# A change to a kernel

A Trainium2 kernel in raw Bass. Each change is traced through the code before it is run; then its result is given, and at the end why.

## The inputs

From the reference program:

~~~python
kernel_name = 'mk_recurrent_d1_jaxref_r4_f577cb'
_drawn_inputs = setup_inputs
def setup_inputs(seed: int=0):
    np.random.seed(seed)
    _w = jnp.asarray
    def _L0_attn_setup():
        import jax, jax.numpy as jnp
        import numpy as np
        NUM_HEADS = 16
        key = jax.random.key(seed)
        ks = jax.random.split(key, 5)
        B, S, H = (2, 512, 256)
        scale = 0.02
        return {'x': jax.random.normal(ks[0], (B, S, H), dtype=jnp.float32), 'w_qkv': jax.random.normal(ks[1], (H, 3 * H), dtype=jnp.float32) * scale, 'b_qkv': jax.random.normal(ks[2], (3 * H,), dtype=jnp.float32) * scale, 'w_out': jax.random.normal(ks[3], (H, H), dtype=jnp.float32) * scale, 'b_out': jax.random.normal(ks[4], (H,), dtype=jnp.float32) * scale}
    _L0_attn_in = _L0_attn_setup()
    def _L0_ffn_setup():
        import jax, jax.numpy as jnp
        import numpy as np
        import math
        D_IN = 256
        FEATURES = (1024, 1024, 256)
        BATCH, SEQ = (8, 512)
        def _conn_dense(kernel_bool, x):
            w = jnp.where(kernel_bool, jnp.float32(1.0), jnp.float32(-1.0))
            return x @ w
        key = jax.random.key(seed)
        kx, kk0, kk1, kk2 = jax.random.split(key, 4)
        x = jax.random.normal(kx, (BATCH, SEQ, D_IN), dtype=jnp.float32)
        k0 = jax.random.randint(kk0, (2 * D_IN, FEATURES[0]), 0, 2).astype(jnp.bool_)
        k1 = jax.random.randint(kk1, (FEATURES[0], FEATURES[1]), 0, 2).astype(jnp.bool_)
        k2 = jax.random.randint(kk2, (FEATURES[1], FEATURES[2]), 0, 2).astype(jnp.bool_)
        s0 = jnp.asarray(1.0 / math.sqrt(2 * D_IN), dtype=jnp.float32)
        s1 = jnp.asarray(1.0 / math.sqrt(FEATURES[0]), dtype=jnp.float32)
        s2 = jnp.asarray(1.0 / math.sqrt(FEATURES[1]), dtype=jnp.float32)
        return {'x': x, 'k0': k0, 'k1': k1, 'k2': k2, 's0': s0, 's1': s1, 's2': s2}
    _L0_ffn_in = _L0_ffn_setup()
    _d = {'L0_attn_x': _L0_attn_in['x'], 'L0_attn_w_qkv': _L0_attn_in['w_qkv'], 'L0_attn_b_qkv': _L0_attn_in['b_qkv'], 'L0_attn_w_out': _L0_attn_in['w_out'], 'L0_attn_b_out': _L0_attn_in['b_out'], 'L0_ffn_k0': _L0_ffn_in['k0'], 'L0_ffn_k1': _L0_ffn_in['k1'], 'L0_ffn_k2': _L0_ffn_in['k2'], 'L0_ffn_s0': _L0_ffn_in['s0'], 'L0_ffn_s1': _L0_ffn_in['s1'], 'L0_ffn_s2': _L0_ffn_in['s2']}
    _x0 = _d['L0_attn_x']
    _d['L0_attn_x'] = jax.random.normal(jax.random.fold_in(jax.random.key(seed), 1), (4, 2048, 256), dtype=_x0.dtype)
    del _x0
    return _d
def setup_inputs(seed=0):
    import zlib
    import numpy as np
    out = dict(_drawn_inputs(seed))
    spreads = {}
    factors = {'L0_attn_w_qkv': 6.412,
     'L0_attn_b_qkv': 6.394,
     'L0_attn_w_out': 4.859,
     'L0_attn_b_out': 5.461}
    for name, (base, spread) in spreads.items():
        noise = np.random.default_rng([zlib.crc32(name.encode()), seed]).standard_normal(out[name].shape)
        drawn = base * np.exp(spread * noise) if base else spread * noise
        out[name] = jnp.asarray(drawn.astype(out[name].dtype))
    for name, factor in factors.items():
        out[name] = (out[name] * factor).astype(out[name].dtype)
    return out
~~~

## The kernel

This version passes the check below. Parts that the changes do not touch are left out, as marked.

~~~python
from contextlib import ExitStack
import numpy as np
import concourse.bass as bass
from concourse import mybir
F32 = mybir.dt.float32
F32R = mybir.dt.float32r
U8 = mybir.dt.uint8
ALU = mybir.AluOpType
ACT = mybir.ActivationFunctionType
AX_X = mybir.AxisListType.X
P = 128
B, S, H = 4, 2048, 256
HEADS, HD = 16, 16
EPS = 1e-5
F0 = 1024
CHUNK = 512
TT = CHUNK // P
NCHUNK = B * S // CHUNK
CPB = S // CHUNK
KH = H // P
KF = F0 // P
GH = 4
NG = HEADS // GH
GROUPS = B * NG
GW = GH * HD
VW = 32
DMA = 16
HI, LO = 0, 1
SPLIT = 2
Q_PARTS = (HI, HI, LO)
K_PARTS = (HI, LO, HI)
PARTS = len(Q_PARTS)
DEPTH = HD * PARTS
DEPTH_MAX = DEPTH + SPLIT
HALF = P // 2
HALVES = 2
PAIRS = GH // HALVES
PIECE = 256
PIECES = B * S // PIECE
PPC = CHUNK // PIECE
FPU = 2
USES = KF // FPU
K_SLOTS = CPB + 2
LOADED_EARLY = (3, 2)
COMPUTING = 4
def k_slot(kc, par):
    return kc if kc < 2 else 2 * kc - 2 + par
class Scratch:
    def __init__(self, nc):
        self.qk = nc.dram_tensor("qk_parts", [2, B, CPB, H, SPLIT, CHUNK], F32, kind="Internal").ap()
        self.v = nc.dram_tensor("v_plain", [NCHUNK, P, TT, H], F32, kind="Internal").ap()
        self.xT = nc.dram_tensor("xn_T", [NCHUNK, P, KH, CHUNK], F32, kind="Internal").ap()
        self.gate = nc.dram_tensor("gate", [NCHUNK, P, TT, H], F32, kind="Internal").ap()
        self.oT = nc.dram_tensor("heads_T", [NCHUNK, H, CHUNK], F32, kind="Internal").ap()
        self.sums = nc.dram_tensor("sums", [NCHUNK, HEADS, CHUNK], F32, kind="Internal").ap()
        self.inv = nc.dram_tensor("inv_sums", [NCHUNK, HEADS, CHUNK], F32, kind="Internal").ap()
class Kept:
    def __init__(self, nc, ctx):
        def sb(name, shape, dt=F32):
            return ctx.enter_context(nc.sbuf_tensor("k_" + name, shape, dt))
# ... lines 61 to 71 left out
        self.q_loaded = [ctx.enter_context(nc.semaphore(f"k_q_loaded{c}")) for c in range(CPB)]
        self.k_loaded = [ctx.enter_context(nc.semaphore(f"k_k_loaded{c}")) for c in range(CPB)]
        self.x_loaded = ctx.enter_context(nc.semaphore("k_x_loaded"))
        self.qk_stored, self.v_stored, self.xT_stored = (
            [ctx.enter_context(nc.semaphore(f"k_{name}{n}")) for n in range(2)] for name in ("qk", "v", "xT"))
        self.through = ctx.enter_context(nc.semaphore("k_through"))
        self.stored = ctx.enter_context(nc.semaphore("k_stored"))
def load_parts(sp, scratch, w, dst, parts, g, c, done):
    b, gg = g // NG, g % NG
    for r, part in enumerate(parts):
        src = scratch.qk[w, b, c, gg * GW:(gg + 1) * GW, part]
        src = src.rearrange("(p j d) n -> j d p n", j=HALVES, d=HD)
        for j in range(HALVES):
            row = j * HALF + r * HD
            sp.dma_start(dst[row:row + HD].bitcast(F32), src[j]).then_inc(done, DMA)
def normalise_and_project(nc, block, x, w_qkv, b_qkv, k0, k1, k2, s0, s1, s2, scratch, kept):
    LN_STEPS = 3
    FIRST_LOADS = 2
    VU = TT // 2
    with ExitStack() as ctx:
        def sb(name, shape, dt=F32):
            return ctx.enter_context(nc.sbuf_tensor("a_" + name, shape, dt))
        def pb(name, shape):
            return ctx.enter_context(nc.psum_tensor("a_" + name, shape, F32))
        def sem(name):
            return ctx.enter_context(nc.semaphore("a_" + name))
# ... lines 98 to 147 left out
        QK_STORES = 2 * KH
        x_t = x.rearrange("b s h -> (b s) h")
        def over_chunks(chunk):
            for i in range(NCHUNK):
                chunk(i, i // 2, i % 2, NCHUNK - 1 - i)
        @block.sync
        def _(sp):
            def load_x(j, par):
                src = x_t[j * CHUNK:(j + 1) * CHUNK, :].rearrange("(t p) h -> p t h", p=P)
                sp.dma_start(xs[par][:], src).then_inc(x_loaded[par], DMA)
# ... lines 158 to 164 left out
            def store_xT(j, par):
                sp.wait_ge(xT_copied, (j + 1) * KH)
                sp.dma_start(scratch.xT[j], xT[par][:]).then_inc(xT_stored[par], DMA)
# ... lines 168 to 215 left out
            def turn(j, par):
                pe.wait_ge(xn_ready, (j + 1) * TT)
                if j > 0:
                    pe.wait_ge(xT_copied, j * KH)
                for ft in range(KH):
                    for t in range(TT):
                        mm = pe.transpose(turned[:, ft, t * P:(t + 1) * P], xs[par][:, t, ft * P:(ft + 1) * P],
                                          kept.identity[:])
                    mm.then_inc(turned_ready, 1)
# ... lines 225 to 261 left out
            def std_of(j):
                act.wait_ge(var_ready, j + 1)
                act.activation(std[:], var[:], ACT.Sqrt).then_inc(std_ready, 1)
            def copy_high(j, par):
                for ft in range(KH):
                    act.wait_ge(turned_ready, j * KH + ft + 1)
                    act.activation(xT_hi[par][:, ft, :], turned[:, ft, :], ACT.Copy).then_inc(xT_high, 1)
            def copy_whole(j, half, par):
                act.wait_ge(xT_stored[par], (half + 1) * DMA)
                for ft in range(KH):
                    act.wait_ge(xT_low, j * KH + ft + 1)
                    act.activation(xT[par][:, ft, :], turned[:, ft, :], ACT.Copy).then_inc(xT_copied, 1)
# ... lines 274 to 311 left out
            act.wait_ge(consts, 3)
            act.wait_ge(biases_loaded, DMA)
            over_chunks(chunk)
            act.wait_ge(v_done, (NCHUNK + 1) * VU)
            act.wait_ge(w_ready, KF + 2 + KH)
            act.sem_inc(kept.through, 1)
        @block.vector
        def _(dve):
            dve.sem_inc(qk_low, 2 * KH)
            def statistics(j, half, par, tokens):
                if tokens[0] == 0:
                    dve.wait_ge(x_loaded[par], (half + 1) * DMA)
                for t in tokens:
                    dve.bn_stats(stats[:, t, :], xs[par][:, t, :]).then_inc(ln_stat, 1)
            def variance(j):
                dve.wait_ge(ln_stat, (j + 1) * TT)
                dve.sem_inc(waited, 1)
                for t in range(TT):
                    dve.bn_aggr(mean_var[:, t, :], stats[:, t, :]).then_inc(ln_aggr, 1)
                dve.wait_ge(ln_aggr, (j + 1) * TT)
                dve.tensor_scalar(var[:], mean_var[:, :, 1], EPS, None, ALU.add).then_inc(var_ready, 1)
            def deviation(j):
                at = j * LN_STEPS
                dve.wait_ge(std_ready, j + 1)
                dve.reciprocal(inv[:], std[:]).then_inc(ln_step, 1)
                dve.wait_ge(ln_step, at + 1)
                dve.tensor_tensor(newton[:], var[:], inv[:], ALU.mult).then_inc(ln_step, 1)
                dve.wait_ge(ln_step, at + 2)
                dve.tensor_tensor(newton[:], newton[:], std[:], ALU.add).then_inc(ln_step, 1)
                dve.wait_ge(ln_step, at + 3)
                dve.reciprocal(inv[:], newton[:]).then_inc(rstd_ready, 1)
                dve.wait_ge(rstd_ready, 2 * j + 1)
                dve.tensor_scalar(rstd[:], inv[:], 2.0, None, ALU.mult).then_inc(rstd_ready, 1)
            def scaled(j, par, tokens):
                dve.wait_ge(rstd_ready, 2 * j + 2)
                for t in tokens:
                    dve.tensor_scalar(xs[par][:, t, :], xs[par][:, t, :], mean_var[:, t, 0:1], rstd[:, t:t + 1],
                                      ALU.subtract, ALU.mult).then_inc(xn_ready, 1)
            def split_x(j, par):
                for ft in range(KH):
                    dve.wait_ge(xT_high, j * KH + ft + 1)
                    dve.tensor_tensor(xT_lo[par][:, ft, :], turned[:, ft, :], xT_hi[par][:, ft, :].bitcast(F32),
                                      ALU.subtract).then_inc(xT_low, 1)
            def chunk(i, half, par, left):
                def low(m):
                    dve.wait_ge(qk_high, i * 2 * KH + m + 1)
                    dve.scalar_tensor_tensor(qk_parts[par][:, m, LO, :], qk_ps[:, m], bqk[:, m:m + 1],
                                             qk_parts[par][:, m, HI, :].bitcast(F32), ALU.add, ALU.subtract
                                             ).then_inc(qk_low, 1)
                ahead = left > 1
                low(0)
                if ahead:
                    statistics(i + 2, half + 1, par, (0, 1))
                low(1)
                if ahead:
                    statistics(i + 2, half + 1, par, (2, 3))
                low(2)
                if ahead:
                    variance(i + 2)
                low(3)
                if ahead:
                    deviation(i + 2)
                if left:
                    split_x(i + 1, 1 - par)
                if ahead:
                    scaled(i + 2, par, range(TT))
                if KH <= i < 2 * KH:
                    k = i - KH
                    dve.wait_ge(w0_first, k + 1)
                    dve.scalar_tensor_tensor(kept.w0[:, k, :], k0s[:, 1, k, :], -2.0, kept.w0[:, k, :].bitcast(F32),
                                             ALU.mult, ALU.add).then_inc(w_ready, 1)
            for j in range(2):
                statistics(j, 0, j, range(TT))
                variance(j)
                if j == 1:
                    split_x(0, 0)
                deviation(j)
                scaled(j, j, range(TT))
                if j == 0:
                    dve.wait_ge(wqkv_split, 1)
                    dve.tensor_tensor(wqkv_lo[:], wqkv[:], wqkv_hi[:].bitcast(F32), ALU.subtract).then_inc(wqkv_split, 1)
            dve.wait_ge(biases_loaded, DMA)
            dve.wait_ge(scales_loaded, 3 * DMA)
            dve.tensor_scalar(positive[:], scales[:, 0:2], 0.0, None, ALU.is_gt).then_inc(signs, 1)
            dve.tensor_scalar(negative[:], scales[:, 0:2], 0.0, None, ALU.is_lt).then_inc(signs, 1)
            dve.wait_ge(signs, 2)
            dve.tensor_tensor(kept.sign[:], positive[:], negative[:], ALU.subtract).then_inc(signs, 1)
            dve.wait_ge(signs, 3)
            dve.tensor_tensor(kept.gate_scale[:, 0:2], scales[:, 0:2], kept.sign[:], ALU.mult).then_inc(signs, 1)
            dve.wait_ge(signs, 4)
            dve.tensor_tensor(kept.gate_scale[:, 2:3], kept.gate_scale[:, 0:1], kept.gate_scale[:, 1:2],
                              ALU.mult).then_inc(signs, 1)
            dve.wait_ge(signs, 5)
            dve.tensor_scalar(kept.gate_scale[:, 2:3], kept.gate_scale[:, 2:3], scales[:, 2:3], 4.0, ALU.mult,
                              ALU.mult).then_inc(signs, 1)
            dve.wait_ge(signs, 6)
            dve.tensor_scalar(kept.gate_scale[:, 3:4], kept.gate_scale[:, 2:3], -1.0, None, ALU.mult).then_inc(signs, 1)
            over_chunks(chunk)
            dve.wait_ge(qk_low, (NCHUNK + 1) * 2 * KH)
            dve.sem_inc(kept.through, 1)
KB = S // P
P_SLOTS = 4
U_SLOTS = 2
SIG_PARTS = 8
PV_LAG, M_LEAD = 2, 21
LEAD, CATCH_UP = 14, 40
FINISH = 9
BANKS = 7
def main_steps():
    out = []
    for c in reversed(range(CPB)):
        first = TT * c
        order = list(range(KB - 1, first + TT - 1, -1)) + [first + 3, first, first + 2, first + 1]
        for n, kb in enumerate(order):
            cols = min(CHUNK, (kb - first + 1) * P)
            out.append((c, kb, cols, n == 0, n == len(order) - 1))
    return out
def max_units():
    return [(pair, ib, kc, max(ib * P, kc * CHUNK))
            for c in reversed(range(CPB)) for kc in range(CPB - 1, c - 1, -1)
            for ib in range(TT * c, TT * (c + 1)) for pair in range(PAIRS)]
STEPS = len(main_steps())
TOTAL = GROUPS * STEPS
def max_step(j):
    if j < LEAD:
        return j - LEAD
    caught_up = CATCH_UP + M_LEAD
    if j < caught_up:
        return int((j - LEAD) * CATCH_UP / (caught_up - LEAD))
    return j - M_LEAD
def pieces_in_order():
    per = PPC * CPB
    last = [PPC * c + k for c in reversed(range(NCHUNK - CPB, NCHUNK)) for k in range(PPC)]
    return list(range(PIECES - per)) + last
def network_uses():
    out = []
    for k in range(PIECES):
        if k == 0:
            out += [("L0", 0, q, 8) for q in range(USES)]
        out += [("L1", k, q, 32) for q in range(USES)]
        if k + 1 < PIECES:
            out += [("L0", k + 1, q, 8) for q in range(USES)]
        out.append(("L2", k, 0, 32))
    return out
COMBINE = (("fetch", 0), ("fetch_heads", 0), ("bias", 2), ("invert", 3), ("spread", 5), ("scale", 7), ("project", 10))
COMBINE_LATE = (("fetch", 0), ("fetch_heads", 0), ("bias", 1), ("invert", 2), ("spread", 3), ("scale", 4),
                ("project", 6))
COMBINE_LAST = COMBINE_LATE[:-1] + (("project", 5),)
def side_events():
    out = [(-LEAD - 1, 3.7, "split_x", 0), (-LEAD - 1, 3.8, "load_bias"), (-LEAD - 1, 3.9, "stored"),
           (4, 1.5, "spread_bias"), (8, 1.0, "fold_bias")]
    for n in range(GROUPS):
        for at, c, what in ((-32, 3, "load_q"), (-31, 3, "load_k"), (-26, 2, "load_q"), (-25, 2, "load_k"),
                            (-14, 1, "load_q"), (-4, 1, "load_k"), (0, 0, "load_q"), (1, 0, "load_k"),
                            (-12, 3, "load_v"), (-8, 2, "load_v"), (-5, 1, "load_v"), (-1, 0, "load_v"),
                            (-9, 3, "place_v"), (-5, 2, "place_v"), (-1, 1, "place_v"), (3, 0, "place_v")):
            if n == 0 and what != "place_v":
                if c in LOADED_EARLY and what != "load_v":
                    continue
                at = min(at, -LEAD - 1)
            out.append((n * STEPS + at, 3.5, what, n, c))
    chunks = [(n * STEPS + 11, n - NG, COMBINE) for n in range(NG, GROUPS - 1)]
    base = (GROUPS - 1) * STEPS
    chunks += [(base, NCHUNK - CPB - 1, COMBINE), (base + 12, NCHUNK - 1, COMBINE_LATE),
               (base + 20, NCHUNK - 2, COMBINE_LATE), (base + 28, NCHUNK - 3, COMBINE_LATE),
               (base + 35, NCHUNK - 4, COMBINE_LAST)]
    for e, (t, i, stages) in enumerate(chunks):
        for n, (what, gap) in enumerate(stages):
            if what in ("bias", "scale", "project"):
                out += [(t + gap + half, 1.0 + 0.001 * n, what, e, i, half) for half in range(2)]
            else:
                out.append((t + gap, 3.7 + 0.001 * n, what, e, i))
    out += [(base + 34, 3.9, "last_weights"), (TOTAL + PV_LAG, 1.0, "last_sums")]
    return out + [(TOTAL + PV_LAG, 2.0 + half, "last_project", half) for half in range(2)]
class Plan:
    STREAM = 2400.0
    ENTER = {"R": 0.207, "F": 0.207, "V": 0.12}
    SEEN, FREED = 0.28, 0.18
    EXP, MAX, MASKED_MAX = (1430.0, 0.119), (960.0, 0.065), (960.0, 0.2)
    ENOUGH = {"F": 5, "V": 4}
    STRETCH, SLACK = 12, 40
    STAY, SOON = 0.25, 0.6
    WAITING = 3
    AHEAD = 2
    def __init__(self):
        self.steps, self.units, self.uses = main_steps(), max_units(), network_uses()
        self.out, self.banks = [], {}
        self.counts, self.last = {"exp": 0, "ring": 0, "f": 0}, {}
        self.clock = {"PE": 0.0, "ACT": 0.0, "DVE": 0.0, "POOL": 0.0}
        self.release = [0.0] * BANKS
        self.mode = None
        self.side = sorted(side_events(), key=lambda e: e[:2])
        self.due = []
        self.scores = self.maxima = self.products = 0
        self.use = self.done = self.split = 0
        self.matmuls = self.begun = 0
        self.needed, self.split_at = {}, []
        self.span = None
        self.probs_at, self.rows_at = {}, {}
        self.turns = []
    def emit(self, what, *args):
        self.out.append((what, *args))
        return len(self.out) - 1
    def reads(self, engine, ready, rate, columns):
        start = max(self.clock[engine], ready + self.SEEN)
        self.clock[engine] = start + rate[1] + columns / rate[0]
        return self.clock[engine] + self.FREED
    def take(self, key, kind):
        bank = min(range(BANKS), key=lambda n: self.release[n])
        self.clock["PE"] = max(self.clock["PE"], self.release[bank])
        self.release[bank] = float("inf")
        self.counts[kind] += 1
        self.banks[key] = (bank, *self.last.get(bank, (None, 0)))
        self.last[bank] = (kind, self.counts[kind])
        return bank
    def enter(self, mode):
        if self.mode != mode:
            self.clock["PE"] += self.ENTER[mode]
            self.mode = mode
    def end_span(self):
        if self.span:
            self.emit("F", *self.span)
            self.span = None
    def step(self):
        if self.scores == 0:
            return min(0, self.maxima // 4 - LEAD)
        if self.scores < 2 * TOTAL:
            return self.scores // 2
        return max(TOTAL, self.products + PV_LAG)
    def later(self, t, place, what, *args):
        self.side.append((t, place, what, *args))
        self.side.sort(key=lambda e: e[:2])
    def beside(self, t):
        while self.side and self.side[0][0] < t:
            _, _, what, *args = self.side.pop(0)
            if what in ("fold_bias", "project", "last_sums", "last_project"):
                self.due.append((what, *args))
            else:
                if what == "fetch" and self.due:
                    self.enter("F")
                    self.whole_array()
                if what in ("bias", "scale", "place_v", "gate"):
                    self.clock["POOL"] += {"bias": 2.5, "scale": 1.3, "place_v": 0.5, "gate": 1.3}[what]
                elif what in ("recip", "invert"):
                    self.clock["DVE"] += 0.48
                self.end_span()
                self.emit(what, *args)
    def whole_array(self):
        while self.turns and self.turns[0][2] <= self.clock["PE"]:
            n, c, _ = self.turns.pop(0)
            self.end_span()
            at = self.emit("negmax", n, c)
            bank = self.take((at, 0), "ring")
            self.clock["PE"] += 0.08
            self.release[bank] = self.reads("DVE", self.clock["PE"], self.MAX, 400)
            self.rows_at[n, c] = self.release[bank] + 4.5
        while self.due:
            self.end_span()
            event = self.due.pop(0)
            at = self.emit(*event)
            bank = self.take((at, 0), "ring")
            self.clock["PE"] += 1.73 if event[0] == "project" else 0.6
            self.release[bank] = self.reads("DVE", self.clock["PE"], self.MAX, 600)
            self.clock["DVE"] += 0.7
    def network_behind(self):
        total = sum(use[3] for use in self.uses)
        lead = 28 * 11
        if self.scores == 0:
            return lead * min(1.0, self.maxima / (4 * LEAD)) - self.matmuls
        return lead + (total - lead) * min(1.0, self.scores / 2 / (TOTAL - FINISH)) - self.matmuls
    def network_from(self):
        if self.use == len(self.uses):
            return float("inf")
        if self.done > 0:
            return 0.0
        kind, k, q, _ = self.uses[self.use]
        start = min(self.release)
        if kind != "L0" and q == 0:
            start = max(start, self.split_at[self.needed[kind, k] - 1])
        return start
    def scores_from(self):
        t = self.scores // 2
        if t == TOTAL or t >= self.products + P_SLOTS:
            return float("inf")
        g, s = divmod(t, STEPS)
        return self.rows_at.get((g, self.steps[s][0]), float("inf"))
    def maxima_from(self):
        if self.maxima == GROUPS * len(self.units):
            return float("inf")
        t = self.scores // 2 + self.AHEAD if self.scores else float("inf")
        return 0.0 if max_step(self.maxima // 2) <= t else float("inf")
    def products_from(self):
        t = self.products
        return self.probs_at[t] if t < self.scores // 2 else float("inf")
    def take_scores(self):
        t, pair = divmod(self.scores, 2)
        g, s = divmod(t, STEPS)
        c, kb, cols, _, _ = self.steps[s]
        at = self.emit("S", g, s, pair)
        taken = [self.take((at, half), "exp") for half in range(HALVES)]
        self.clock["PE"] += cols / self.STREAM
        for bank in taken:
            self.release[bank] = self.reads("ACT", self.clock["PE"], self.EXP, cols)
        self.scores += 1
        if pair == 1:
            self.probs_at[t] = self.release[taken[1]]
            if kb < TT * (c + 1):
                self.emit("mask", g, s)
                self.clock["POOL"] = max(self.clock["POOL"], self.probs_at[t]) + 0.64
                self.probs_at[t] = self.clock["POOL"] + 0.1
    def take_maxima(self):
        n, u = divmod(self.maxima, len(self.units))
        pair, ib, kc, k0 = self.units[u]
        cols = CHUNK - k0 % CHUNK
        at = self.emit("M", n, u)
        taken = [self.take((at, half), "ring") for half in range(HALVES)]
        self.clock["PE"] += cols / self.STREAM
        for bank in taken:
            self.release[bank] = self.reads("DVE", self.clock["PE"], self.MASKED_MAX if kc == ib // TT else self.MAX, cols)
        self.maxima += 1
        if u + 1 == len(self.units) or self.units[u + 1][1] // TT != ib // TT:
            self.emit("neg", n, ib // TT)
            self.clock["DVE"] += 0.25
            self.turns.append((n, ib // TT, self.clock["DVE"] + 0.2))
    def take_products(self):
        g, s = divmod(self.products, STEPS)
        c, _, cols, _, stop = self.steps[s]
        self.emit("PV", g, s)
        self.clock["PE"] += 4 * cols / self.STREAM
        self.products += 1
        if stop:
            self.emit("out", g, c)
            self.clock["ACT"] = max(self.clock["ACT"], self.clock["PE"] + self.SEEN) + 0.5
            self.later(self.step() + 1, 0.0, "keep", g, c)
    def take_network(self, count):
        kind, k, q, total = self.uses[self.use]
        if self.done == 0:
            if kind == "L1" and q in (0, 2) and k + 1 < PIECES:
                self.end_span()
                self.emit("load_x" if q == 0 else "split_x", k + 1)
                self.clock["POOL"] += 0.0 if q == 0 else 1.9
            self.take(("F", self.use), "f")
        bank = self.banks["F", self.use][0]
        count = min(count, total - self.done)
        lo, self.done = self.done, self.done + count
        if self.span:
            lo = self.span[6]
        end = self.done == total
        self.span = (self.use, self.split, self.needed.get((kind, k), 0), k, kind, q, lo, self.done, end)
        self.clock["PE"] += 0.1177 * count
        self.matmuls += count
        if not end:
            return
        self.end_span()
        if kind == "L2":
            self.release[bank] = self.reads("ACT", self.clock["PE"], self.EXP, 1400)
            self.clock["POOL"] = max(self.clock["POOL"], self.release[bank]) + 1.0
            t = self.step()
            per = 2 if k + 1 < PIECES else SIG_PARTS
            for part in range(SIG_PARTS):
                self.later(t + 2 + part // per, 0.3 + 2 * (part % per) / per, "recip", k, part)
            self.later(t + 2 + SIG_PARTS // per, 0.6, "gate", k)
        else:
            if self.split >= U_SLOTS:
                self.clock["ACT"] = max(self.clock["ACT"], self.split_at[self.split - U_SLOTS])
            self.release[bank] = self.reads("ACT", self.clock["PE"], self.EXP, 640)
            self.clock["POOL"] = max(self.clock["POOL"], self.release[bank]) + 1.95
            self.split_at.append(self.clock["POOL"] + 0.1)
            self.split += 1
            self.needed["L1" if kind == "L0" else "L2", k] = self.split
        self.use += 1
        self.done = 0
    def choose(self):
        now = self.clock["PE"]
        rows = min(self.scores_from(), self.maxima_from()) <= now
        pair = sorted(self.release)[1]
        behind = self.network_behind()
        late = behind > 0 and self.scores // 2 > TOTAL - STEPS
        network = self.network_from() <= now and behind > -self.SLACK
        products = self.products_from() <= now
        waiting = self.scores // 2 - self.products
        if self.mode == "R":
            self.begun = self.matmuls
            if rows and pair <= now + self.STAY:
                return "R"
            if products and (waiting >= self.WAITING and not late or not network):
                return "V"
            return "F" if network else "V" if products else None
        free = sum(at <= now + self.SOON for at in self.release)
        if self.mode == "F":
            if network and (self.matmuls - self.begun < self.STRETCH or late):
                return "F"
            if rows and free >= self.ENOUGH["F"]:
                return "R"
            if products and waiting >= self.WAITING:
                return "V"
            if network:
                return "F"
        elif rows and free >= self.ENOUGH["V"]:
            return "R"
        if products:
            return "V"
        if network:
            self.begun = self.matmuls
            return "F"
        return "R" if rows and pair <= now + 0.4 else None
    def wait(self):
        now = self.clock["PE"]
        pair = sorted(self.release)[1]
        coming = [max(at, pair) for at in (self.scores_from(), self.maxima_from())]
        coming += [self.products_from(), self.network_from()] + [at for _, _, at in self.turns]
        if self.network_behind() <= -self.SLACK:
            coming[3] = float("inf")
        coming = [at for at in coming if now < at < float("inf")]
        if coming:
            self.clock["PE"] = min(coming) + 0.001
        else:
            self.SLACK += 8
        self.end_span()
        self.whole_array()
    def made(self):
        self.beside(-LEAD)
        while self.scores < 2 * TOTAL or self.products < TOTAL or self.use < len(self.uses):
            self.beside(self.step())
            kind = self.choose()
            if kind is None:
                self.wait()
                continue
            if kind != "F":
                self.end_span()
            self.enter(kind)
            if kind == "R":
                scores = self.scores_from() <= self.clock["PE"]
                if scores and self.maxima_from() <= self.clock["PE"]:
                    ahead = max_step(self.maxima // 2) - self.scores // 2
                    scores = ahead >= self.AHEAD or ahead > -2 and self.clock["ACT"] <= self.clock["DVE"]
                if scores:
                    self.take_scores()
                else:
                    self.take_maxima()
            elif kind == "V":
                self.take_products()
            else:
                self.whole_array()
                self.take_network(2)
        self.end_span()
        self.beside(float("inf"))
        self.whole_array()
        return self.out, self.banks
def attend_and_combine(nc, block, x, b_qkv, w_out, b_out, out, scratch, kept):
    steps, units = main_steps(), max_units()
    SCORES = STEPS * GH
    diagonal = [s for s, (c, kb, *_) in enumerate(steps) if kb < TT * (c + 1)]
    last_step = [max(s for s in range(STEPS) if steps[s][0] == c) for c in range(CPB)]
    last_key = [max(s for s in range(STEPS) if steps[s][0] == 0 and steps[s][1] // TT == kc) for kc in range(CPB)]
    order, banks = Plan().made()
    pieces = pieces_in_order()
    first_layer = {e[4]: e[1] for e in order if e[0] == "F" and e[5] == "L0" and e[9]}
    ROWS = HALVES * SPLIT
    NROWS = HALVES * PAIRS * TT
    with ExitStack() as ctx:
        def sb(name, shape, dt=F32):
            return ctx.enter_context(nc.sbuf_tensor("b_" + name, shape, dt))
        def pb(name, shape):
            return ctx.enter_context(nc.psum_tensor("b_" + name, shape, F32))
        def sem(name):
            return ctx.enter_context(nc.semaphore("b_" + name))
        identity, mask, kst, vst, qst, xf = kept.identity, kept.mask, kept.kst, kept.vst, kept.qst, kept.xf
        probs = sb("probs", [P, P_SLOTS, GH, CHUNK])
        gate = sb("gate", [P, TT, H])
        xs = sb("xs", [P, TT, H])
        heads_T = sb("heads_T", [P, KH, CHUNK])
        inv = sb("inv", [P, KH, CHUNK])
        v_in = sb("v_in", [P, CPB, TT, GW])
        part_max = [sb(f"part_max{n}", [P, NROWS, CPB]) for n in range(2)]
        neg_max = sb("neg_max", [P, P])
        max_parts = sb("max_parts", [NROWS, SPLIT, P], F32R)
        sums_T = sb("sums_T", [P, CHUNK])
        x_hi = sb("x_hi", [P, KH, PIECE], F32R)
        x_lo = sb("x_lo", [P, KH, PIECE], F32R)
        u = sb("u", [P, U_SLOTS, FPU, PIECE])
        u0_hi = sb("u0_hi", [P, KF, PIECE], F32R)
        u0_lo = sb("u0_lo", [P, KF, PIECE], F32R)
        u1_hi = sb("u1_hi", [P, KF, PIECE], F32R)
        u1_lo = sb("u1_lo", [P, KF, PIECE], F32R)
        z = sb("z", [P, FPU, H])
        sig = sb("sig", [P, FPU, H])
        gt = sb("gt", [P, FPU, H])
        wo = sb("wo", [P, KH, H])
        bo = sb("bo", [P, H])
        bv = sb("bv", [P, KH])
        sums = sb("sums", [P, HEADS * CHUNK // P])
        gated_bias = inv[:].rearrange("p k n -> p (k n)").rearrange("p (t h) -> p t h", h=H)
        LAST_HEADS = (NG - 1) * GH
        LAST_ROWS = LAST_HEADS * HD - P
        sum_of, wo_last = xf[:, 0, 0:P], xf[:, 1, 0:H]
        bv_wide = heads_T[:, :, 0:P]
        ps = pb("ps", [P, BANKS, CHUNK])
        pv_ps = pb("pv_ps", [P, CHUNK])
        padded = sem("padded")
        q_loaded, k_loaded, x_loaded = kept.q_loaded, kept.k_loaded, kept.x_loaded
        v_loaded = [sem(f"v_loaded{c}") for c in range(CPB)]
        v_placed = sem("v_placed")
        s_ready = sem("s_ready")
        exp_done = sem("exp_done")
        masked = sem("masked")
        pv_done = sem("pv_done")
        out_done = sem("out_done")
        ring_ready, ring_read = sem("ring_ready"), sem("ring_read")
        neg_done = sem("neg_done")
        max_high = sem("max_high")
        max_rows = sem("max_rows")
        o_stored = [sem(f"o_stored{c}") for c in range(CPB)]
        O_STORES = GH + 1
        weights, bv_spread, bias_added = sem("weights"), sem("bv_spread"), sem("bias_added")
        fetched, sums_fetched, heads_fetched = sem("fetched"), sem("sums_fetched"), sem("heads_fetched")
        FETCHES = 2
        gated, bias_done = sem("gated"), sem("bias_done")
        inverted, inv_stored, inv_spread = sem("inverted"), sem("inv_stored"), sem("inv_spread")
        PER = P // HD
        scaled = sem("scaled")
        y_gated, y_ready, y_stored = sem("y_gated"), sem("y_ready"), sem("y_stored")
        last_blank, last_loaded = sem("last_blank"), sem("last_loaded")
        last_summed, last_inverted, last_scaled = sem("last_summed"), sem("last_inverted"), sem("last_scaled")
        last_projected, last_gated = sem("last_projected"), sem("last_gated")
        x_high, x_split = sem("x_high"), sem("x_split")
        f_ready, f_read = sem("f_ready"), sem("f_read")
        u_high, u_split = sem("u_high"), sem("u_split")
        sig_added, sig_done = sem("sig_added"), sem("sig_done")
        gate_done, gate_stored = sem("gate_done"), sem("gate_stored")
        x_t, out_t = (a.rearrange("b s h -> (b s) h") for a in (x, out))
        def chunk_of(c):
            return CPB - 1 - c
        def gate_of(e, half):
            return gt[:] if e == NCHUNK - 1 and half == 1 else gate[:, half * FPU:(half + 1) * FPU]
        def f_bank(use):
            return ps[:, banks["F", use][0]].rearrange("p (t n) -> p t n", t=FPU)
        @block.sync
        def _(sp):
            def tokens(a, i):
                return a[i * CHUNK:(i + 1) * CHUNK, :].rearrange("(t p) h -> p t h", p=P)
            sp.wait_ge(kept.through, COMPUTING)
            uses = 0
            for what, *arg in order:
# ... lines 856 to 900 left out
                elif what == "fetch":
# ... lines 902 to 904 left out
                    halves = range(PPC if e < NCHUNK - 1 else 1)
                    sp.wait_ge(gate_stored, (max(pieces.index(PPC * i + k) for k in halves) + 1) * DMA)
                    rows = slice(0, len(halves) * FPU)
                    sp.dma_start(gate[:, rows], scratch.gate[i, :, rows, :]).then_inc(fetched, DMA)
                    sp.dma_start(xs[:], tokens(x_t, i)).then_inc(fetched, DMA)
                elif what == "fetch_heads":
# ... lines 911 to 955 left out
                elif what == "load_x":
# ... lines 957 to 961 left out
                    sp.dma_start(xf[:], src).then_inc(x_loaded, DMA)
                elif what == "gate":
                    k, = arg
                    r = pieces[k]
                    if k + 1 == PIECES:
                        continue
                    sp.wait_ge(gate_done, k + 1)
                    sp.dma_start(scratch.gate[r // PPC, :, r % PPC * FPU:(r % PPC + 1) * FPU, :], gt[:]
                                 ).then_inc(gate_stored, DMA)
                elif what == "stored":
# ... lines 972 to 987 left out
        def _(pool):
            pool.wait_ge(kept.through, COMPUTING)
            for what, *arg in order:
# ... lines 991 to 1012 left out
                elif what == "F":
                    use, split, need, k, kind, q, lo, hi, end = arg
                    if end and kind == "L2":
                        pool.wait_ge(f_read, use + 1)
                        pool.tensor_scalar(sig[:], sig[:], 1.0, 1.0, ALU.mult, ALU.add).then_inc(sig_added, 1)
                    elif end:
# ... lines 1019 to 1023 left out
                        pool.tensor_tensor(u_lo[:, tiles], u[:, split % U_SLOTS], u_hi[:, tiles].bitcast(F32),
                                           ALU.subtract).then_inc(u_split, 1)
                elif what == "gate":
                    k, = arg
                    pool.wait_ge(sig_done, (k + 1) * SIG_PARTS)
# ... lines 1029 to 1062 left out
            def claimed(use):
                bank, reader, count = banks[use]
                if reader == "exp":
                    pe.wait_ge(exp_done, count)
                elif reader == "ring":
                    pe.wait_ge(ring_read, count)
                elif reader == "f":
                    pe.wait_ge(f_read, count)
                return ps[:, bank]
# ... lines 1072 to 1175 left out
        def _(act):
            act.wait_ge(kept.through, COMPUTING)
            for place, (what, *arg) in enumerate(order):
# ... lines 1179 to 1198 left out
                elif what == "F":
                    use, split, need, k, kind, q, lo, hi, end = arg
                    if not end:
                        continue
                    if kind == "L2":
                        if k > 0:
                            act.wait_ge(gate_done, k)
# ... lines 1206 to 1216 left out
        def _(dve):
# ... lines 1218 to 1220 left out
            def filled(use):
                nonlocal uses
                uses += 1
                dve.wait_ge(ring_ready, uses)
                return ps[:, banks[use][0]]
            for place, (what, *arg) in enumerate(order):
                if what == "M":
                    g, at = arg
                    pair, ib, kc, k0 = units[at]
                    for j in range(HALVES):
                        row = (j * PAIRS + pair) * TT + ib % TT
                        dst, src = part_max[ib // TT % 2][:, row, kc:kc + 1], filled((place, j))[:, 0:CHUNK - k0 % CHUNK]
                        if kc == ib // TT:
                            dve.tensor_tensor_reduce(src, src, mask[:, 0:CHUNK - k0 % CHUNK], 1.0, -3.0e38, ALU.add,
                                                     ALU.max, dst).then_inc(ring_read, 1)
                        else:
                            dve.tensor_reduce(dst, src, AX_X, ALU.max).then_inc(ring_read, 1)
                elif what == "neg":
                    g, c = arg
                    dve.wait_ge(ring_read, uses)
                    dve.tensor_reduce(neg_max[:, 0:NROWS], part_max[c % 2][:, :, c:CPB], AX_X, ALU.max,
                                      negate=True).then_inc(neg_done, 1)
                elif what == "negmax":
# ... lines 1244 to 1250 left out
                    dve.tensor_tensor(max_parts[:, LO, :], src, max_parts[:, HI, :].bitcast(F32),
                                      ALU.subtract).then_inc(ring_read, 1)
                elif what == "recip":
                    k, part = arg
                    if part == 0:
# ... lines 1256 to 1296 left out
def build(nc, a, out):
    scratch = Scratch(nc)
    with ExitStack() as ctx:
        kept = Kept(nc, ctx)
        block = ctx.enter_context(nc.Block())
        normalise_and_project(nc, block, a["L0_attn_x"], a["L0_attn_w_qkv"], a["L0_attn_b_qkv"], a["L0_ffn_k0"],
                              a["L0_ffn_k1"], a["L0_ffn_k2"], a["L0_ffn_s0"], a["L0_ffn_s1"], a["L0_ffn_s2"],
                              scratch, kept)
        attend_and_combine(nc, block, a["L0_attn_x"], a["L0_attn_b_qkv"], a["L0_attn_w_out"], a["L0_attn_b_out"], out, scratch, kept)
INPUTS = ("L0_attn_x", "L0_attn_w_qkv", "L0_attn_b_qkv", "L0_attn_w_out", "L0_attn_b_out",
          "L0_ffn_k0", "L0_ffn_k1", "L0_ffn_k2", "L0_ffn_s0", "L0_ffn_s1", "L0_ffn_s2")
def kernel(**inputs):
# ... lines 1309 to 1313 left out
    for name in INPUTS:
# ... lines 1315 to 1317 left out
        args[name] = nc.dram_tensor(name, array.shape, mybir.dt.from_np(array.dtype), kind="ExternalInput").ap()
    out = nc.dram_tensor("out", [B, S, H], F32, kind="ExternalOutput").ap()
# ... lines 1320 to 1323 left out
~~~

## The check

Each version is built for the chip and then run in the instruction-level simulator with its race detector on. The run must end, and the outputs must be finite and agree with the reference within bounds. A version can fail by a data race, a semaphore race, a deadlock, NaN or inf, wrong values, a read of memory that it has not written, or a refusal by the build. The simulator fills memory that was never written with NaN and refuses most reads of bytes that still belong to an earlier tile.

## Change 1, to the kernel above

~~~diff
--- before.py
+++ after.py
@@ -509,6 +509,7 @@
         self.span = None
         self.probs_at, self.rows_at = {}, {}
         self.turns = []
+        self.copied = 0.0
     def emit(self, what, *args):
         self.out.append((what, *args))
         return len(self.out) - 1
@@ -602,7 +603,7 @@
         return 0.0 if max_step(self.maxima // 2) <= t else float("inf")
     def products_from(self):
         t = self.products
-        return self.probs_at[t] if t < self.scores // 2 else float("inf")
+        return max(self.probs_at[t], self.copied) if t < self.scores // 2 else float("inf")
     def take_scores(self):
         t, pair = divmod(self.scores, 2)
         g, s = divmod(t, STEPS)
@@ -641,7 +642,7 @@
         self.products += 1
         if stop:
             self.emit("out", g, c)
-            self.clock["ACT"] = max(self.clock["ACT"], self.clock["PE"] + self.SEEN) + 0.5
+            self.copied = self.reads("ACT", self.clock["PE"], self.EXP, CHUNK)
             self.later(self.step() + 1, 0.0, "keep", g, c)
     def take_network(self, count):
         kind, k, q, total = self.uses[self.use]
~~~

### Trace

1. The hunks, in order.
 - `Plan.__init__`: a new float `self.copied = 0.0`. Host-side state only; no buffer, bank or semaphore.
 - `products_from`: the earliest modelled time of the next PV step becomes `max(self.probs_at[t], self.copied)`.
 - `take_products`: at a `stop` step, `self.clock["ACT"]` was advanced by `max(ACT, PE + SEEN) + 0.5`; now `self.copied = self.reads("ACT", self.clock["PE"], self.EXP, CHUNK)` advances it and records a release time.

2. Legality of the new call. `reads(self, engine, ready, rate, columns)` computes `start = max(clock, ready + SEEN)`, sets the clock to `start + rate[1] + columns / rate[0]`, and returns it plus `FREED`. With `EXP = (1430.0, 0.119)` and `CHUNK = 512` the addition is 0.119 + 0.358 = 0.477, against 0.5 before. The returned value is 0.18 later. `self.copied` is set in `__init__` before `made()` runs. No name is missing.

3. What changes in the kernel: only the list `order` and the map `banks`. Every engine walks the same `order`. Question: do the semaphore counts depend on a particular order? `claimed` waits on `exp_done`, `ring_read` or `f_read` with counts recorded by `take` in emission order (`self.counts[kind]`, `self.last[bank]`). These are recomputed from the new plan. `filled` counts `uses` in emission order, and `neg` waits `ring_read >= uses`. Both adapt to order.

4. Can planning fail to end? `products_from` can now return a time later than PE's clock. `choose` then finds `products` false, and may return None. `wait` collects `coming`, which includes `self.products_from()`; where that is finite and greater than now, PE's clock jumps to at most `self.products_from() + 0.001`. Example: stop at PE = 100, ACT = 100.2: start 100.28, clock 100.757, copied 100.937. The wait reaches 100.938 and products become eligible. If `coming` is empty, `SLACK` grows by 8 as before. The last stop sets `copied`, but then `products == TOTAL` and `probs_at[t]` with t = TOTAL is never evaluated, because `t < self.scores // 2` fails first. The conditional expression guards the lookup. The loop ends.

5. Deadlock between scores and products: `scores_from` returns infinity when `t >= products + P_SLOTS`, so at most 4 steps are ahead. Products then wait only for `probs_at[t]` and `copied`, finite times. The dependency runs out-copy to next PV, matching the single `pv_ps` accumulator. The unseen PE code for PV must already wait on `out_done` for that bank, since one `pv_ps` tensor is reused by every (g, c); the plan's time never supplied that safety.

6. Side events keyed by step. `beside(self.step())` fires events by step count, where `step()` follows `scores // 2`, so most placements hold relative to scores. Question: can `keep` land after a consumer of the chunk, or PV past events such as `place_v` and `load_v`? `later(self.step() + 1, 0.0, "keep", g, c)` is relative to scores at the time of the stop. Products trail scores by up to 4 steps. `place_v` for (n, 3) is at n*STEPS - 9. `main_steps` has 16 blocks less first per c: c=3 has 4, c=2 has 8, c=1 has 12, c=0 has 16, so STEPS = 40. Products of step s are emitted no later than when scores reach s + 4.

7. Tight places: `v` for chunk 3 of the next group is placed at step n*40 - 9, so old chunk-3 keys must be used by then; `last_key` for kc = 3 is the c=0 step with kb 15..12, s = 24..27, so s = 27. Placement at 31 = 27 + 4. With `scores // 2 = 31`, the event at time 31 is emitted when `beside(t)` has t > 31, hence scores has 32 steps, which requires products > 27, thus 28 done. The P_SLOTS bound holds on every plan: score step 31 needs `31 < products + 4`, so products >= 28. kc = 2 uses end at s = 31, placed at 35: the same. kc = 1 ends at 35, placed at 39; kc = 0 ends at 39, placed at 43. All are closed by the slot bound, not by timing.

8. `keep` against the combine: the final stop of a group is at step 39, emitted by scores 43, keep by about 44–45. COMBINE fetch for that group's chunk is at n*40 + 11, with n the next group, = step 51 counted from that group's own origin. For the final group, c=3 stop is s=3, latest keep about base + 8 or 9, fetch at base + 12. c=2 stop s=11, keep by 17, fetch 20. c=1 stop s=23, keep by 29, fetch 28 with `fetch_heads` also at 28.

9. That last one merits refining: score step t = 27 needs products >= 24, so step 23's product is done by scores = 27 steps. `step()` is then at most 27, keep at 28, place 0.0. Fetch sits at 28 with place 3.7, after keep. Similarly c=0: stop s=39 is reached after scores end; at scores 40, step() is max(TOTAL, products + 2). With products = 40, step() = base + 42, keep at base + 43. The c=0 fetch at base + 35 belongs to chunk NCHUNK - 4, which by `chunk_of` is c = 3 reversed or c = 0; i = NCHUNK - 1 - k is c = 3 - k, thus c=0.

10. That chunk uses `last_sums` at TOTAL + 2 and `last_project`, and `LAST_HEADS` handles the final group's heads separately; 42 against stop 39. `last_sums` at 42 with place 1.0 fires when step() > 42, or at the final `beside(inf)`, where sorting puts 42 before keep at 43, on every plan: the stop always sees step() = 42. So this order is unaltered by the change.

11. Network pieces: `needed`, `split_at` and `u` slots follow emission order. `gate` of the last pieces against `fetch` at base + 12..35: `gate_stored` waits need the pieces' gates emitted earlier in sp's walk. `pieces_in_order` puts the last four chunks last-first, and `network_behind` paces use by scores with `late` catching up. The change shifts PE time by fractions of a microsecond at 64 stops... corrected: GROUPS * CPB = 16 * 4 = 64 stops. At a late stop the change favours network work over V, so gates move earlier if at all. The pace target is `TOTAL - FINISH`, bounded by scores.

12. Weighing. The change retimes a model; safety rests on waits built from emission counts and on the `P_SLOTS` bound. The riskiest place is the last chunks' `fetch` needing gates from the network before it in `order`; the `sp.wait_ge(gate_stored, ...)` line keeps data right, and only a large slip would deadlock. The left-out waits for PV on `out_done` are not visible. A pass is forecast.

Verdict before the run: it passes the check (chance of passing: 87 in 100).

### Result

The version deadlocked.

~~~text
DeadlockException: Deadlock detected!
simulate(): machine quiescent with 23 timeline(s) still parked — deadlock:
  core 0 I-28040: parked on SemWait { wait: SyncWait { sync_type: semaphore, id: 193, ant_name: Some("b_f_read"), wait_mode: sem_ge_imm, wait_value: Some(274), wait_reg: None }, receive_overhead_ns: 12 }
  core 0 I-35655: parked on SemWait { wait: SyncWait { sync_type: semaphore, id: 198, ant_name: Some("b_gate_done"), wait_mode: sem_ge_imm, wait_value: Some(29), wait_reg: None }, receive_overhead_ns: 4 }
  core 0 I-41888: parked on SemWait { wait: SyncWait { sync_type: semaphore, id: 159, ant_name: Some("b_ring_ready"), wait_mode: sem_ge_imm, wait_value: Some(2570), wait_reg: None }, receive_overhead_ns: 7 }
[cut]
~~~

## Trying a fix

The first parked line wants `b_f_read` at 274, the second `b_gate_done` at 29. L2 of piece k is use 12 + 9k for every piece but the last, so k = 29 is use 273: Pool waits `f_read >= use + 1` = 274. Before that L2, ACT waits `gate_done >= k` = 29, which needs Pool's `gate` 28, so `order` holds `gate` 28 after L2 of 29: a cycle. `ring_ready` 2570 is likely its consequence. `take_network` files `gate` six steps after L2, yet nothing stops the next L2 ending sooner; `late`, true past step 600, lets the network catch up 192 matmuls in a burst. The change's `copied` term in `products_from` or its new ACT time moved the plan there. A repair must emit owed `recip` and `gate` events before the next L2's last `F`. Holding the network instead could stall near TOTAL, where `step()` stops.

~~~diff
--- before.py
+++ after.py
@@ -664,4 +664,13 @@
         if not end:
             return
+        if kind == "L2":
+            owed = [e for e in self.side if e[2] in ("recip", "gate") and e[3] < k]
+            self.side = [e for e in self.side if e not in owed]
+            for _, _, what, *args in owed:
+                if what == "gate":
+                    self.clock["POOL"] += 1.3
+                else:
+                    self.clock["DVE"] += 0.48
+                self.emit(what, *args)
         self.end_span()
         if kind == "L2":
~~~

The eight `recip` events and the `gate` of an earlier piece now precede the `F` that ends the next L2 on every plan, in their sorted order, so Pool reaches `gate` 28 before waiting for `f_read` 274. They need the earlier L2, already emitted, and the `gate` also `gate_stored` for the gates before it, which stand earlier in `order`. Counts stay the same. The risk is a second order fault in the retimed plan: a `fetch` ahead of its gates, or a `keep` behind a later `out`. Catching up from step 601 leaves margin for the fetches. Chance of passing: 83 in 100.

The patched version passed the check.

The pass confirms that emitting owed `recip` and `gate` before the closing `F` cures the cycle; on a chip it was not run. The lines in which ACT raises `f_read` and Pool raises `gate_done` are left out, so those two links of the cycle are read from the waits and the counts. The burst of 192 matmuls is inferred, and "`late`, true past step 600" also needs `behind > 0`. Assigning `b_gate_done` to ACT is inference too: SP's `gate` 28 waits for 29 as well. The patch gives up some spreading of `recip`. `fetch` against `gate` still rests on timing.

## Why change 1 failed

The rule comes from the code: every engine walks one `order`, and Pool stops at the closing `F` entry of piece k+1's `L2`, so the `gate` entry of piece k must stand before it. The plan files the eight `recip` entries of piece k ahead of its `gate`, which waits for `sig_done`. Nothing in `Plan` enforced that. Before the change, only the particular modelled times kept the entries in that order. The waits are circular in the program itself, so a chip would hang too (not run).

The trace in hindsight. Step 11 went wrong: "At a late stop the change favours network work over V, so gates move earlier if at all." The gate of a piece is queued by `step()`, hence by scores and products, while the next `L2` moves with network work. Favouring the network brings that `L2` closer to a `gate` still queued. The step assumed that the two move together, and examined only `gate_stored` against `fetch`.

Step 3 asked whether counts depend on order, but looked only at `claimed`, `filled` and `neg`. It did not visit ACT's `act.wait_ge(gate_done, k)` or Pool's `pool.wait_ge(f_read, use + 1)`. Read beside `later(t + 2 + SIG_PARTS // per, 0.6, "gate", k)`, those lines show an order that nothing guards.

Step 12 named the late `fetch` as a deadlock risk; that is a different wait. Its claim that safety rests on emission counts and the `P_SLOTS` bound is false: neither orders piece k's `gate` before piece k+1's `L2`. Step 4 showed that planning ends, which says nothing about the emitted program. Step 10 took the sorted order for the emitted one: `beside` only puts `last_sums` into `due`, and the final `whole_array` emits it after the `keep` at 43. That slip has no part in this deadlock. The patched version puts that order into the plan itself.

To carry over. When a change retimes a planner whose one list all engines walk, check every wait whose producer is queued by step count while its consumer is queued by modelled time. Here, confirm that piece k's `gate` precedes the closing `F` of piece k+1's `L2`.
